# A change to a kernel

A Trainium2 kernel in raw Bass. Each change is traced through the code before it is run; then its result is given, and at the end why.

## The inputs

From the reference program:

~~~python
kernel_name = 'mk_adaln_d2_jaxref_r8_0a8568'
~~~

The reference program's inputs, by name, type and shape:

~~~text
L0_attn_x: float32 [8, 512, 128]
L0_attn_ddlerp_w: float32 [128, 128]
L0_attn_mix_r: float32 [128]
L0_attn_mix_k: float32 [128]
L0_attn_mix_v: float32 [128]
L0_attn_mix_g: float32 [128]
L0_attn_mix_w: float32 [128]
L0_attn_r_w: float32 [128, 128]
L0_attn_k_w: float32 [128, 128]
L0_attn_v_w: float32 [128, 128]
L0_attn_g_w: float32 [128, 128]
L0_attn_w_w: float32 [128, 128]
L0_attn_out_w: float32 [128, 128]
L0_attn_gn_weight: float32 [128]
L0_attn_gn_bias: float32 [128]
L0_ffn_ln_scale: float32 [128]
L0_ffn_ln_bias: float32 [128]
L0_ffn_gate_w: float32 [8, 128]
L0_ffn_Wg: float32 [8, 128, 256]
L0_ffn_Wu: float32 [8, 128, 256]
L0_ffn_Wd: float32 [8, 256, 128]
L0_ffn_sWg: float32 [128, 256]
L0_ffn_sWu: float32 [128, 256]
L0_ffn_sWd: float32 [256, 128]
L0_c: float32 [8, 128]
L0_wmod: float32 [128, 768]
L1_attn_pos_emb: float32 [1024, 128]
L1_attn_global_memory: float32 [1, 64, 128]
L1_attn_conv_w: float32 [128, 128, 4]
L1_attn_conv_b: float32 [128]
L1_attn_gate_w: float32 [256, 128]
L1_attn_gate_b: float32 [128]
L1_attn_out_w: float32 [128, 128]
L1_attn_out_b: float32 [128]
L1_ffn_Wgate: float32 [128, 8]
L1_ffn_bgate: float32 [8]
L1_ffn_W1: float32 [8, 128, 256]
L1_ffn_b1: float32 [8, 256]
L1_ffn_W2: float32 [8, 128, 256]
L1_ffn_b2: float32 [8, 256]
L1_ffn_Wg: float32 [8, 256, 256]
L1_ffn_bg: float32 [8, 256]
L1_ffn_Wl: float32 [8, 256, 256]
L1_ffn_bl: float32 [8, 256]
L1_ffn_W3: float32 [8, 256, 128]
L1_ffn_b3: float32 [8, 128]
L1_c: float32 [8, 128]
L1_wmod: float32 [128, 768]
~~~

## The kernel

This version passes the check below. Parts that the changes do not touch are left out, as marked.

~~~python
from contextlib import ExitStack
import concourse.bass as bass
from concourse import mybir
F32 = mybir.dt.float32
I32 = mybir.dt.int32
U32 = mybir.dt.uint32
ALU = mybir.AluOpType
ACT = mybir.ActivationFunctionType
AX = mybir.AxisListType.X
P = 128
NB, T = 8, 512
NT = T // P
H, DH = 16, 8
E, F = 8, 256
FC = F // P
# ... lines 16 to 18 left out
NHG = H // HG
CAP = NB * T + P
MAXB = 2 * NB * T // P + E
YPAD = 2 * NB * T
ROW = P + 2
# ... lines 24 to 38 left out
def build(nc, io):
    nc.disable_value_cache = True
    with ExitStack() as ctx:
# ... lines 42 to 52 left out
        b12 = sb("b12", [P, E, 2 * F])
        wrep = b12[:, 0:4, :].rearrange("p a n -> p (a n)").rearrange("p (i j n) -> p i j n", i=2, j=DH)
# ... lines 55 to 61 left out
        gatetmp = sb("gatetmp", [P, E])
        rbias = sb("rbias", [P, 2, E])
        wsh = sb("wsh", [P, 2 * F])
        wshd = sb("wshd", [P, FC, P])
        w0uv = sb("w0uv", [P, E, 2 * F])
        w0d = sb("w0d", [P, E, FC, P])
        w12 = sb("w12", [P, E, 2 * F])
        wgl = sb("wgl", [P, E, FC, 2 * F])
        w1d = sb("w1d", [P, E, FC, P])
        bgl = w0uv
        b3 = w0d[:, 0:4, :, :].rearrange("p a c n -> p (a c) n")
        posT = sb("posT", [P, T])
        convw = sb("convw", [P, 4, P])
        gwT = sb("gwT", [P, 2, P])
        wo1 = sb("wo1", [P, P])
        outb = sb("outb", [1, P])
        ones1 = sb("ones1", [1, P])
        gtT = sb("gtT", [P, 2 * G])
        x = sb("x", [P, NT, P])
        X = x[:, :, :]
        xh = sb("xh", [P, NT, P])
        hh = sb("hh", [P, 2, T])
        acc, h2T = hh[:, 0, :].rearrange("p (t d) -> p t d", t=NT), hh[:, 1, :]
        pay = sb("pay", [P, 2, NT, ROW])
        h2 = pay[:, 0, :, 0:P]
        stats, mv = sb("stats", [P, NT, 6]), sb("mv", [P, NT, 2])
        veps, rstd = sb("veps", [P, NT]), sb("rstd", [P, NT])
        nhalf = sb("nhalf", [P, NT])
        hT = sb("hT", [P, T + 1])
        rows = sb("rows", [P, 12, T])
        dT, tT, eT, aT_, bT_, xr, xv, kS, dec, gs, tg, y1 = (rows[:, i, :] for i in range(12))
        gm = [w0uv[:, 4 * i:4 * i + 4, :].rearrange("p a (c k) -> p (a c) k", k=2 * G) for i in range(2)]
        w0d_rows = w0d[:, :, :, :].rearrange("p a c n -> p (a c n)").rearrange("p (a n) -> p a n", n=T)
        lgT = [rows[:, 3:5, :], w0d_rows[:, 0:2, :]]
        oT = w0d_rows[:, 2, :]
        xhf = w0d_rows[:, 3, :].rearrange("p (t d) -> p t d", t=NT)
        h2T1 = rows[:, 8, :]
        xTs = [hT[:, 1:T + 1], wsh[:, :]]
        xf = wa0[:, 0:NT, :]
        statsf, mvf = sb("statsf", [P, NT, 6]), sb("mvf", [P, NT, 2])
        vepsf, rstdf = sb("vepsf", [P, NT]), sb("rstdf", [P, NT])
        mgb = wa0[:, NT, :]
        eT2 = rows[:, 9:11, :].rearrange("p a (c k) -> p a c k", c=HG)
# ... lines 105 to 112 stand in the diff
        late = wgl[:, :, :, :].rearrange("p e c n -> p (e c) n")
        xrs, xvs = (xr, late[:, 0, :]), (xv, late[:, 1, :])
        kSs, decs = (kS, late[:, 2, :]), (dec, late[:, 3, :])
        gss = (gs, late[:, 4, :])
        sq, accS = late[:, 5, :], late[:, 6, :]
        xa, xha, xd, on = (late[:, i, :].rearrange("p (t d) -> p t d", t=NT) for i in range(7, 11))
        mgd = late[:, 11, 0:P]
        s_sb = late[:, 12:14, :]
        a_sb = late[:, 14:16, :]
        xins = (sb("xin", [P, 2, HB, ROW])[:, :, :, :],
                region[:, 5:8, :].rearrange("p a n -> p (a n)")[:, 0:2 * HB * ROW].rearrange("p (h k n) -> p h k n", h=2, k=HB))
        bxT = rows[:, 0:2, :]
        bS = rows[:, 2:6, :]
        bZ = rows[:, 6:8, :].rearrange("p a (c n) -> p (a c) n", c=2)
        bT = rows[:, 8:10, :].rearrange("p a (c n) -> p (a c) n", c=2)
        bO = rows[:, 10:12, :].rearrange("p a (c n) -> p (a c) n", c=2)
        bG = region[:, 0:2, :].rearrange("p a (c n) -> p (a c) n", c=2)
        bYs = tuple(r.rearrange("p h (k d) -> p h k d", k=HB) for r in (region[:, 2:4, :], hh[:, :, :]))
        bYb = region[:, 4, :].rearrange("p (k d) -> p k d", k=HB)
        gnr = sb("gnr", [P, 3, NT * H])
        owg = sb("owg", [P, P])
        obg = sb("obg", [1, P])
        lg = sb("lg", [P, NT, E])
        srt, ex = sb("srt", [P, NT, E]), sb("ex", [P, NT, E])
        idx = sb("idx", [P, NT, E], U32)
        idxf = sb("idxf", [P, NT, E])
        rsm = sb("rsm", [P, 6, NT])
        oh = sb("oh", [P, 2, NT, E])
        msum = sb("msum", [P, NT, E])
        base = sb("base", [P, NT + 1, E])
        pos = sb("pos", [P, NT, E])
        slotf = sb("slotf", [P, 2, NT])
        slot = sb("slot", [P, 2, NT], U32)
        dcur = sb("dcur", [P, 2, NT])
        tnb = sb("tnb", [1, 3, E])
        tnbi = sb("tnbi", [1, E], I32)
        tcmp = region[0:1, 6:8, :].rearrange("p a n -> p (a n)")[:, 0:MAXB * E].rearrange("p (j e) -> p j e", e=E)
        tf = sb("tf", [1, 4, MAXB])
        tab = sb("tab", [1, 2, MAXB], I32)
        padrow = sb("padrow", [1, E], I32)
        vaug = [sb(f"vaug{i}", [P, NT, H, DH + 1]) for i in range(2)]
        gaug = [sb(f"gaug{i}", [P, H, DH + 1]) for i in range(2)]
        eG = hh[:, :, :].rearrange("p a (h k) -> p a h k", h=HG)
        eL = sb("eL", [P, 2, HG, P])[:, :, :, :]
        eS = (eG, eL)
# ... lines 158 to 164 stand in the diff
                 "b_uv b_su b_a b_y b_acc b_x c_x0 st_x0 st_x1 st_xf load_f load_k load_bias load_a load_b0 load_d st_a a_ac f_x pad load_b "
                 "m_tab q_m q_p q_f scattered pay_free copied "
                 "c_xh1 c_tr c_hT c_xT c_conv c_comp c_gaug_t c_gaug c_gm c_xm c_va_t c_va "
                 "c_S c_mx c_sub c_exp c_tr2 c_ev c_pv c_rec c_nrm c_ntr c_nev c_gate c_tm c_dl c_mix c_oT c_owg "
                 "c_proj c_x c_xh2 c_h2p c_h2T c_lg r1 r1d r1x r1t r1w "
                 "c_h2").split()
        M_NAMES = "ld00 ld01 ld10 ld11 sc00 sc01 sc10 sc11 tin xT up s z tz zT dn s2 g o to oT out yb y".split()
        names += [f"load_y{b}" for b in range(NB // 2)]
        names += ["m_" + n for n in M_NAMES]
        class Semaphores(dict):
            def __missing__(self, name):
                assert name in names, name
                self[name] = sem(name)
                return self[name]
        S = Semaphores()
        R_STEPS = (19, 18)
        ROUTE_BANK = (6, 2)
        block = ctx.enter_context(nc.Block())
        def bc(ap, n, axis):
            ap = ap.unsqueeze(axis)
            shape = list(ap.shape)
            shape[axis] = n
            return ap.to_broadcast(shape)
# ... lines 188 to 194 stand in the diff
                 (w12[:, :, :], io["w12"]), (w1d[:, :, :, :], io["w1d"]),
                 (io["slots"][E * CAP:E * CAP + E * P, :], io["padrows"][E * P:2 * E * P, :])]
        rows_of = lambda ap: ap.rearrange("b (t p) d -> b p t d", p=P)
        xsrc, xres = rows_of(io["x"]), rows_of(io["xres"])
        yres = io["y"][0:YPAD, :].rearrange("(b t p k) d -> b p t k d", b=NB, t=NT, k=2)
        xall = region[:, NB:2 * NB, :].rearrange("p b (t d) -> p b t d", t=NT)
        gball = w0d[:, 4:8, :, :].rearrange("p a c n -> p (a c) n")
        yall = wgl[:, :, :, :].rearrange("p b c (t d) -> p b (c t d)", d=P).rearrange("p b (t k d) -> p b t k d", t=NT, k=2)
        xout = io["out"].rearrange("b (t p) d -> b p t d", p=P)
        SCAT = 2 * NT * 16
        TAB_STEPS, Q_STEPS, MOD_STEPS = 17, 12, 6
        SCALE = float(DH) ** -0.5
        NU = NT * 2 * NHG
        STEP_OF, total_steps = {}, 0
        for u in range(NU):
            total_steps += 1 if (u // NHG) % 2 == 0 else 2
            STEP_OF[u] = total_steps
        def score_bank(u):
            return (0, 1, 7)[u % NU % 3]
        def steps(b, u):
            return b * total_steps + STEP_OF[u] if u >= 0 else (b - 1) * total_steps + STEP_OF[u + NU]
        def attention_rows(eng, front, step):
            front(0, 0)
            step(0, 0, True, False, True)
            with eng.Fori(0, NB // 2 - 1) as g:
                step(g * 2 + 1, 1, True, True, True)
                step(g * 2 + 2, 0, True, True, True)
            step(NB - 1, 1, True, True, False)
            step(NB, 0, False, True, False)
        def passes(eng, l, body):
            with eng.Fori(0, PASSES // 2) as i:
                body(i * 2 + l * PASSES, i, 0, False)
                body(i * 2 + (l * PASSES + 1), i, 1, False)
            body((l + 1) * PASSES - 1, PASSES // 2, 0, True)
        def experts_of(engine, l, g):
            n = (g - l * PASSES) * 2 * HB
            ap = tab[0:1, 1, n:n + 2 * HB] if isinstance(n, int) else tab[0:1, 1, bass.ds(n, 2 * HB)]
            return nc.values_load_multi_w_load_instructions(ap, engines=[engine], min_val=0, max_val=E - 1)[1]
        def uses(l, i, p):
            return i + l * ((PASSES + 1) // 2 - p)
        def blk(ap, l, g, h, k):
            n = (g - l * PASSES) * 2 * HB + h * HB + k
            return ap[:, n:n + 1] if isinstance(n, int) else ap[:, bass.ds(n, 1)]
        TICKS = 2 * DH
        def recurrent_rows(eng, front, step):
            front(0, 0)
            step(0, 0, True, False, True, False)
            step(1, 1, True, True, True, False)
            step(2, 0, True, True, True, True)
            with eng.Fori(1, NB // 2 - 1) as g:
                step(g * 2 + 1, 1, True, True, True, True)
                step(g * 2 + 2, 0, True, True, True, True)
            step(NB - 1, 1, True, True, False, True)
            step(NB, 0, False, True, False, True)
            step(NB + 1, 1, False, False, False, True)
        def settled(eng):
            eng.sem_inc(S["settled"], 1)
        def pad_rows(eng, engine, e0):
            rows_ = nc.values_load_multi_w_load_instructions(padrow[0:1, e0:e0 + E // 2], engines=[engine], min_val=0,
                                                             max_val=(E - 1) * CAP + NB * T)[1]
            for e in range(e0, e0 + E // 2):
                eng.dma_start(io["slots"][bass.ds(rows_[e - e0], P), :], io["padrows"][e * P:(e + 1) * P, :]).then_inc(S["pad"], 16)
        @block.sync
# ... lines 258 to 270 stand in the diff
                sp.wait_ge(S["pad"], (l + 1) * E * 16)
                def load_half(g, p, h):
                    n = (g - l * PASSES) * 2 * HB + h * HB
                    ap = tab[0:1, 0, n:n + HB] if isinstance(n, int) else tab[0:1, 0, bass.ds(n, HB)]
                    r = nc.values_load_multi_w_load_instructions(ap, engines=[mybir.EngineType.SP], min_val=0,
                                                                 max_val=E * CAP + (E - 1) * P)[1]
                    for k in range(HB):
                        sp.dma_start(xins[p][:, h, k, :], io["slots"][bass.ds(r[k], P), :]).then_inc(S[f"m_ld{p}{h}"], 16)
                def load_next(g, i, p):
                    for h in range(2):
                        sp.wait_ge(S[f"m_sc{p}{h}"], uses(l, i, p) * 16 * HB)
                        settled(sp)
                        load_half(g, p, h)
                for p in range(2):
# ... lines 285 to 291 stand in the diff
                load_next((l + 1) * PASSES - 1, PASSES // 2, 0)
            def all_scattered(l):
                for p in range(2):
                    for h in range(2):
                        sp.wait_ge(S[f"m_sc{p}{h}"], uses(l + 1, 0, p) * 16 * HB)
            def one(ap, b):
                return ap[b:b + 1] if isinstance(b, int) else ap[bass.ds(b, 1)]
# ... lines 299 to 305 stand in the diff
                    settled(sp)
                    load_a(i + 1)
                if prev2:
                    sp.dma_start(xd, one(xres, i - 2).squeeze(0)).then_inc(S["load_d"], 16)
                    sp.dma_start(mgd, one(io["mods"][0, :, M_GB * P:(M_GB + 1) * P], i - 2).squeeze(0).partition_broadcast(P)).then_inc(S["load_d"], 16)
                if prev:
                    sp.dma_start(X, one(xsrc, i - 1).squeeze(0)).then_inc(S["load_b0"], 16)
                    sp.dma_start(mrow[:, :, :].rearrange("p k d -> p (k d)"),
                                 one(io["mods"][0, :, :], i - 1).squeeze(0).partition_broadcast(P)).then_inc(S["load_b0"], 16)
                if prev2:
                    sp.wait_ge(S["b_x"], (i - 2) * 2 + 2)
                    settled(sp)
                    sp.dma_start(one(xres, i - 2).squeeze(0), xd).then_inc(S["st_x0"], 16)
                    sp.wait_ge(S["st_x0"], (i - 2) * 16 + 16)
                    settled(sp)
                if prev:
                    sp.wait_ge(S["a_h2"], (i - 1) * 2 + 2)
                    settled(sp)
                    sp.dma_start(one(xres, i - 1).squeeze(0), X).then_inc(S["st_a"], 16)
# ... lines 325 to 333 stand in the diff
                sp.dma_start(yin, one(yres, b).squeeze(0)).then_inc(S["load_f"], 16)
                sp.dma_start(mgb, one(io["mods"][0, :, M_GB * P:(M_GB + 1) * P], b).squeeze(0).partition_broadcast(P)).then_inc(S["load_f"], 16)
            def store_front(b):
                sp.wait_ge(S["c_x0"], b * 3 + 3)
                settled(sp)
                sp.dma_start(one(xres, b).squeeze(0), xf).then_inc(S["st_xf"], 16)
                sp.wait_ge(S["st_xf"], b * 16 + 16)
                settled(sp)
            def front(b, p):
                load_front(b)
                store_front(b)
            def step(i, p, units, prev, nxt):
                if nxt:
                    sp.wait_ge(S["c_xh1"], i * NT + NT)
                    settled(sp)
                    load_front(i + 1)
                if prev:
                    sp.dma_start(X, one(xres, i - 1).squeeze(0)).then_inc(S["load_k"], 16)
                    sp.dma_start(mrow[:, :, :].rearrange("p k d -> p (k d)"),
                                 one(io["mods"][1, :, :], i - 1).squeeze(0).partition_broadcast(P)).then_inc(S["load_k"], 16)
                if nxt:
                    store_front(i + 1)
                if prev:
                    sp.wait_ge(S["c_h2"], (i - 1) * 2 + 2)
                    settled(sp)
                    sp.dma_start(one(xres, i - 1).squeeze(0), X).then_inc(S["st_x1"], 16)
                    sp.wait_ge(S["st_x1"], (i - 1) * 16 + 16)
# ... lines 361 to 367 stand in the diff
            for b in range(NB):
                sp.dma_start(yall[:, b, :, :, :], yres[b]).then_inc(S[f"load_y{b // 2}"], 16)
            for b in range(NB):
                sp.wait_ge(S["f_x"], b * 3 + 3)
                sp.dma_start(xout[b], xall[:, b, :, :]).then_inc(S["stored"], 16)
            sp.wait_ge(S["stored"], NB * 16)
        Xf = X.rearrange("p t d -> p (t d)")
        @block.vector
        def _(v):
            V = nc.vector
            def ln_stats(src, s, b, stats=stats, mv=mv):
                for t in range(NT):
                    V.bn_stats(stats[:, t, :], src[:, t, :]).then_inc(S[s], 1)
                v.wait_ge(S[s], b * 8 + 4)
                settled(v)
                for t in range(NT):
                    V.bn_aggr(mv[:, t, :], stats[:, t, :]).then_inc(S[s], 1)
                v.wait_ge(S[s], b * 8 + 8)
            def router(layer, b, eps, half):
                s = S[f"r{layer}"]
                n = [0]
                def link(ins, wait=True):
                    n[0] += 1
                    ins.then_inc(s, 1)
                    if wait:
                        v.wait_ge(s, b * R_STEPS[layer] + n[0])
                if half == 1:
                    n[0] = R_STEPS[layer] - 6
                    weights(layer, b, eps, link)
                    assert n[0] == R_STEPS[layer], n[0]
                    return
                ps = bank[ROUTE_BANK[layer]][:, 0:NT * E].rearrange("p (t e) -> p t e", e=E)
                v.wait_ge(S["a_lg" if layer == 0 else "c_lg"], b + 1)
                if layer == 0:
                    v.wait_ge(S["a_rs3"], 2 * b + 2)
                    link(V.tensor_tensor(lg[:, :, :], ps, bc(rstd[:, :], E, 2), ALU.mult))
                    link(V.tensor_tensor(lg[:, :, :], lg[:, :, :], bc(rbias[:, 0, :], NT, 1), ALU.add))
                else:
                    link(V.tensor_tensor(lg[:, :, :], ps, bc(rbias[:, 1, :], NT, 1), ALU.add))
                settled(v)
                for t in range(NT):
                    link(V.max(srt[:, t, :], lg[:, t, :]), wait=t == NT - 1)
                settled(v)
# ... lines 411 to 449 left out
            def start_counts():
                V.tensor_copy(base[:, 0, :], consts[:, C_BASE:C_BASE + E]).then_inc(S["prep_q"], 1)
                V.tensor_copy(dcur[:, :, :].rearrange("p k t -> p (k t)"), consts[:, C_DST:C_DST + 2 * NT]).then_inc(S["prep_q"], 1)
# ... lines 453 to 464 left out
                link(V.tensor_scalar(tnbi[:, :], nbf, P - 1.0, None, ALU.add))
                link(V.tensor_scalar(tnbi[:, :], tnbi[:, :], 7, None, ALU.logical_shift_right))
                link(V.tensor_copy(nbf, tnbi[:, :]))
                link(V.memset(one, 1.0))
                link(V.tensor_tensor_scan(out=cum, data0=one, data1=nbf, initial=0.0, op0=ALU.mult, op1=ALU.add))
                link(V.tensor_tensor(tcmp, bc(blk, E, 2), bc(cum, MAXB, 1), ALU.is_ge))
                link(V.tensor_reduce(ej, tcmp, axis=AX, op=ALU.add))
                link(V.tensor_tensor(tcmp, tcmp, bc(nbf, MAXB, 1), ALU.mult))
                link(V.tensor_reduce(sj, tcmp, axis=AX, op=ALU.add))
                link(V.tensor_tensor(sj, blk, sj, ALU.subtract))
                link(V.tensor_scalar(sj, sj, float(P), None, ALU.mult))
                link(V.scalar_tensor_tensor(out=rj, in0=ej, scalar=float(CAP), in1=sj, op0=ALU.mult, op1=ALU.add))
                link(V.tensor_scalar(mj, ej, E - 1.0, None, ALU.min))
                link(V.tensor_copy(tab[:, 0, :], rj))
                link(V.tensor_copy(tab[:, 1, :], mj))
                assert n[0] == TAB_STEPS
            def experts(l):
                def m(x):
                    return S["m_" + x]
                def first(h):
                    for k in range(HB):
                        n = g * 2 * HB + h * HB + k
                        if l == 1:
                            v.wait_ge(m("up"), n + 1)
                            V.tensor_tensor(bS[:, k, :], bank[k][:, :], b12[:, bass.ds(ex_of[h][k], 1), :].squeeze(1), ALU.add).then_inc(m("s"), 1)
                            v.wait_ge(m("s"), n - L1 + 1)
                            V.tensor_tensor(bZ[:, k, :], bS[:, k, 0:F], bS[:, k, F:2 * F], ALU.mult).then_inc(m("z"), 1)
                        else:
                            v.wait_ge(m("g"), n + 1)
                            V.tensor_tensor(bZ[:, k, :], bG[:, k, :], bank[k][:, F:2 * F], ALU.mult).then_inc(m("z"), 1)
                def second(h):
                    v.wait_ge(S["load_bias"], 32)
                    for k in range(HB + 1):
                        n = g * 2 * HB + h * HB + k
                        if k < HB:
                            v.wait_ge(m("dn"), n - L1 + 1)
                            V.tensor_tensor(bS[:, k, :], bank[k][:, :], bgl[:, bass.ds(ex_of[h][k], 1), :].squeeze(1), ALU.add).then_inc(m("s2"), 1)
                        if k:
                            v.wait_ge(m("g"), n)
                            V.tensor_tensor(bO[:, k - 1, :], bG[:, k - 1, :], bS[:, k - 1, F:2 * F], ALU.mult).then_inc(m("o"), 1)
                def last(h):
                    for k in range(HB):
                        n = g * 2 * HB + h * HB + k
# ... lines 508 to 513 stand in the diff
                def body(g_, i, p, last_):
                    nonlocal g, ex_of
                    g = g_
                    if l == 0:
                        first(0)
                        first(1)
                    else:
                        ex = experts_of(mybir.EngineType.DVE, l, g)
                        ex_of = (ex[:HB], ex[HB:])
                        first(0)
                        second(0)
                        first(1)
                        last(0)
                        second(1)
                        last(1)
                g = ex_of = None
                passes(v, l, body)
            def add_experts(b, sem_, X, gate, yin=yin):
                y = yin[:, :, 0, :]
                V.tensor_tensor(y, y, yin[:, :, 1, :], ALU.add).then_inc(S[sem_], 1)
                v.wait_ge(S[sem_], 3 * b + 1)
                V.tensor_tensor(y, y, bc(gate, NT, 1), ALU.mult).then_inc(S[sem_], 1)
                v.wait_ge(S[sem_], 3 * b + 2)
                V.tensor_tensor(X, X, y, ALU.add).then_inc(S[sem_], 1)
                v.wait_ge(S[sem_], 3 * b + 3)
            v.wait_ge(S["load_w"], 16 * len(loads))
            V.memset(nhalf[:, :], -0.5).then_inc(S["prep_v"], 1)
            V.memset(ones1[:, :], 1.0).then_inc(S["prep_v"], 1)
            V.memset(hT[:, 0:1], 0.0).then_inc(S["prep_v"], 1)
            for i in range(2):
                V.memset(vaug[i][:, :, :, :], 1.0).then_inc(S["prep_v"], 1)
                V.memset(gaug[i][:, :, :], 1.0).then_inc(S["prep_v"], 1)
            for i, (w, m) in enumerate(((W_K, V_MIXK), (W_G, V_MIXG), (W_W, V_MIXW))):
                V.tensor_scalar(wmix[:, i, :], wa0[:, w, :], vecs[:, m:m + 1], None, ALU.mult).then_inc(S["prep_v"], 1)
            for i, w in enumerate((W_R, W_V)):
                for j in range(DH):
                    src = wa0[:, w, :].rearrange("p (h c) -> p h c", c=DH)[:, :, j]
                    V.tensor_copy(wrep[:, i, j, :].rearrange("p (h c) -> p h c", c=DH), bc(src, DH, 2)).then_inc(S["prep_v"], 1)
            V.tensor_scalar(gnv[:, 0:2], vecs[:, V_GNW:V_GNB + 1], 0.5, None, ALU.mult).then_inc(S["prep_v"], 1)
            V.tensor_scalar(gnv[:, 2:3], vecs[:, V_GATEB:V_GATEB + 1], 0.5, None, ALU.mult).then_inc(S["prep_v"], 1)
            V.tensor_copy(lnb_bc, vecs[:, V_LNB:V_LNB + 1].to_broadcast([P, P])).then_inc(S["prep_v"], 1)
            V.tensor_scalar(gatetmp[:, :], gate0[:, :], vecs[:, V_LNS:V_LNS + 1], None, ALU.mult).then_inc(S["prep_v"], 1)
            start_counts()
            v.wait_ge(S["small_mm"], 1)
            V.tensor_tensor(gatec[:, 0, :], gatetmp[:, :], bank[7][:, 0:E], ALU.subtract).then_inc(S["small_ev"], 1)
            V.tensor_copy(rbias[:, 0, :], bank[7][:, E:2 * E]).then_inc(S["small_ev"], 1)
            mT = bank[7][:, 64:64 + 8 * NB].rearrange("p (l k b) -> p l k b", l=2, k=4)
            V.tensor_copy(modT[:, :, 0:4:2, :], mT[:, :, 0:4:2, :]).then_inc(S["small_ev"], 1)
            V.tensor_scalar(modT[:, :, 1:4:2, :], mT[:, :, 1:4:2, :], 1.0, None, ALU.add).then_inc(S["small_ev"], 1)
            for l in range(2):
                v.wait_ge(S["mod_mm"], l + 1)
                V.tensor_copy(mods[:, l, :, :], bank[l][0:NB, :].rearrange("b (k d) -> b k d", k=4)).then_inc(S["mod_ev"], 1)
            v.wait_ge(S["mod_ev"], 2)
            V.tensor_scalar(mods[:, :, M_CB, :], mods[:, :, M_CB, :], 1.0, None, ALU.add).then_inc(S["mod_done"], 1)
            v.wait_ge(S["mod_done"], 1)
            V.tensor_scalar(msg, mods, 0.0, 2.0, ALU.is_ge, ALU.mult).then_inc(S["mod_done"], 1)
            V.scalar_tensor_tensor(out=mab, in0=mods, scalar=-1.0, in1=mods, op0=ALU.mult, op1=ALU.max).then_inc(S["mod_done"], 1)
            v.wait_ge(S["mod_done"], 3)
            V.tensor_scalar(mab, mab, 0.25, None, ALU.max).then_inc(S["mod_done"], 1)
            v.wait_ge(S["mod_done"], 4)
            for k in (M_GA, M_GB):
                V.scalar_tensor_tensor(out=mods[:, :, k, :], in0=msg[:, :, k, :], scalar=-1.0, in1=mab[:, :, k, :], op0=ALU.add,
                                       op1=ALU.mult).then_inc(S["mod_done"], 1)
            v.wait_ge(S["mod_done"], MOD_STEPS)
            v.wait_ge(S["prep_q"], 2)
            def stats_first(b):
                v.wait_ge(S["load_a"], 16 * b + 16)
                ln_stats(xa, "ln1_st", b, statsf, mvf)
# ... lines 582 to 607 left out
                V.tensor_tensor(kv[:, j % 2, :], kSs[p], bank[3][:, :], ALU.mult).then_inc(S["a_kv"], 1)
# ... lines 609 to 711 left out
            v.wait_ge(S["prep_q"], 4)
# ... lines 713 to 725 left out
            def unit_max(b, u):
                src = (u // NHG) % 2
                ps = bank[score_bank(u)][:, :].rearrange("p (h k) -> p h k", h=HG)
                v.wait_ge(S["c_S"], b * NU + u + 1)
                if src == 0:
# ... lines 731 to 734 left out
            def less_max(b, u, first):
                src = (u // NHG) % 2
                ps = bank[score_bank(u)][:, :].rearrange("p (h k) -> p h k", h=HG)
                parts = [(0, P, 0, P)] if src == 0 else [(0, WIN, 0, WIN), (WIN, P, WIN, P)]
                v.wait_ge(S["c_mx"], steps(b, u))
                last = max(w for w in range(-NU, u) if (w % NU // NHG) % 2 == src and w % 2 == u % 2)
                if last >= 0 or not first:
                    v.wait_ge(S["c_tr2"], b * NU + last + 1)
                for (p0, p1, k0, k1) in parts:
                    V.tensor_tensor(eS[src][p0:p1, u % 2, :, k0:k1], ps[p0:p1, :, k0:k1],
# ... lines 745 to 817 left out
            V.memset(eL, 0.0).then_inc(S["prep_v"], 1)
            v.wait_ge(S["prep_v"], 31)
# ... lines 820 to 822 left out
            v.wait_ge(S["load_x"], 16 * (1 + NB))
# ... lines 824 to 827 left out
        def _(p):
            G_ = nc.gpsimd
            def ln_scale(s_stats, s_rs, b, veps=veps, mv=mv, rstd=rstd):
                p.wait_ge(S[s_stats], 8 * b + 8)
                settled(p)
# ... lines 833 to 836 left out
            def normalise(s_xh, b, xh=xh, x=x, mv=mv, rstd=rstd):
                for t in range(NT):
                    if t == 0:
                        settled(p)
                    G_.tensor_scalar(xh[:, t, :], x[:, t, :], mv[:, t, 0:1], rstd[:, t:t + 1], ALU.subtract,
                                     ALU.mult).then_inc(S[s_xh], 1)
            def scatter(l, b, k):
# ... lines 844 to 848 left out
                settled(p)
                for t in range(NT):
                    p.indirect_dma_start(io["slots"], bass.IndirectOffsetOnAxis(ap=slot[:, k, t:t + 1], axis=0),
# ... lines 852 to 855 left out
            def results(l):
                def body(g, i, par, last):
                    for h in range(2):
                        for k in range(HB):
                            p.wait_ge(S["m_y"], g * 2 * HB + h * HB + k + 2)
                            settled(p)
                            p.indirect_dma_start(io["y"], bass.IndirectOffsetOnAxis(ap=xins[par][:, h, k, P + 1:P + 2].bitcast(U32), axis=0),
                                                 bYs[par][:, h, k, :], None).then_inc(S[f"m_sc{par}{h}"], 16)
                passes(p, l, body)
            p.wait_ge(S["mod_done"], MOD_STEPS)
            p.sem_inc(S["pay_free"], 1)
            def norm_first(b):
                ln_scale("ln1_st", "ln1_rs", b, vepsf, mvf, rstdf)
                normalise("a_xh1", b, xha, xa, mvf, rstdf)
            def decay(b, p_):
                p.wait_ge(S["a_tz"], b + 1)
                settled(p)
# ... lines 873 to 913 left out
            def local_keys(b, q, half):
                p.wait_ge(S["c_xT"], b + 1)
                settled(p)
# ... lines 917 to 952 left out
        def _(a):
            A = nc.scalar
            a.wait_ge(S["load_w"], 16 * len(loads))
            for l in range(2):
                A.activation(siluc[:, l, :], cT[:, l, :], ACT.Silu).then_inc(S["silu_c"], 1)
            a.wait_ge(S["small_ev"], 4)
            a.wait_ge(S["prep_v"], 30)
# ... lines 960 to 1032 left out
            def experts(l):
# ... lines 1034 to 1050 left out
                def weigh(h, k):
# ... lines 1052 to 1055 left out
                    src = bank[7][:, k * P:(k + 1) * P] if l == 0 else bYb[:, k, :]
                    A.activation(bY[:, h, k, :], src, ACT.Copy, scale=xin[:, h, k, P:P + 1]).then_inc(m("y"), 1)
# ... lines 1058 to 1121 left out
            def exps(b, u):
                src = (u // NHG) % 2
                parts = [(0, P, 0, P)] if src == 0 else [(0, WIN, 0, WIN), (WIN, P, WIN, P)]
                a.wait_ge(S["c_sub"], steps(b, u))
                for (p0, p1, k0, k1) in parts:
                    e_ = eS[src][p0:p1, u % 2, :, k0:k1]
# ... lines 1128 to 1182 left out
        def _(t_):
# ... lines 1184 to 1186 left out
            def transposes(out_bank, src):
                for t in range(NT):
                    ins = nc.tensor.transpose(out_bank[:, tile(t)], src[:, t, :], ident)
                return ins
            def project(out, src, layer):
                for t in range(NT):
                    ins = M(out[:, tile(t)], src[:, tile(t)], owg[:, :], start=True, stop=layer == 0)
# ... lines 1194 to 1205 left out
            t_.wait_ge(S["load_w"], 16 * len(loads))
            t_.wait_ge(S["prep_v"], 30)
            t_.wait_ge(S["silu_c"], 2)
# ... lines 1209 to 1214 left out
            ins.then_inc(S["small_mm"], 1)
            for l in range(2):
                M(bank[l][0:NB, 0:3 * P], siluc[:, l, :], wmod[:, l, 2 * P:5 * P], start=True, stop=True)
                M(bank[l][0:NB, 3 * P:4 * P], siluc[:, l, :], wmod[:, l, 5 * P:6 * P], start=True, stop=True).then_inc(S["mod_mm"], 1)
            t_.wait_ge(S["mod_done"], MOD_STEPS)
            t_.wait_ge(S["small_ev"], 4)
# ... lines 1221 to 1259 left out
            def up(b, c):
                M(bank[(0, 2)[c]][:, :], wsh[:, tile(c)], h2T, start=True, stop=True)
                M(bank[(1, 5)[c]][:, :], wsh[:, F + c * P:F + (c + 1) * P], h2T, start=True, stop=True).then_inc(S["b_uv"], 1)
            def step(i, p, units, prev, nxt, prev2):
                a, b, c, q = i + 1, i - 1, i - 2, 1 - p
                for t in range(TICKS):
# ... lines 1266 to 1272 left out
                    if prev2:
# ... lines 1274 to 1283 left out
                        if t == 4:
                            t_.wait_ge(S["q_f"], (c + 1) * Q_STEPS)
                            t_.wait_ge(S["b_a"], c * FC + FC)
                            for k in range(NT):
                                for f in range(FC):
                                    ins = M(bank[6][:, tile(k)], a_sb[:, f, tile(k)], wshd[:, f, :], start=f == 0, stop=f == FC - 1)
# ... lines 1290 to 1315 left out
            def experts(l):
                def m(x):
                    return S["m_" + x]
                def num(h, k):
                    return g * 2 * HB + h * HB + k
                def inputs_T(h):
                    q = par ^ (h // 2)
                    x_ = xins[q]
                    t_.wait_ge(m(f"ld{q}{h % 2}"), (uses(l, i + (h // 2) * par, q) + 1) * 16 * HB)
                    for k in range(HB):
                        ins = nc.tensor.transpose(bank[4][:, tile(k)], x_[:, h % 2, k, 0:P], ident)
                    ins.then_inc(m("tin"), 1)
                def up(h, k):
                    if k == 0:
                        if h == 0:
                            ex = experts_of(mybir.EngineType.PE, l, g)
                            ex_of[0], ex_of[1] = ex[:HB], ex[HB:]
                        t_.wait_ge(m("xT"), 2 * g + h + 1)
                    w = (w0uv if l == 0 else w12)[:, bass.ds(ex_of[h][k], 1), :].squeeze(1)
                    if h and l == 0:
                        t_.wait_ge(m("z"), num(h, k) - HB + 1)
                    if h and l == 1:
                        t_.wait_ge(m("s2"), num(h, k) - L1 - HB + 1)
                    M(bank[k][:, :], bxT[:, h, tile(k)], w, start=True, stop=True).then_inc(m("up"), 1)
                def turn(h, k, src, s_in, s_out, s_free):
                    n = num(h, k) - (L1 if s_in == "o" else 0)
                    t_.wait_ge(m(s_in), n + 1)
                    if k >= 2:
                        t_.wait_ge(m(s_free), n - 1)
                    for c in range(FC):
                        ins = nc.tensor.transpose(bank[5 + k % 2][:, tile(c)], src[:, k, tile(c)], ident)
                    ins.then_inc(m(s_out), 1)
                def second(h, k):
                    t_.wait_ge(m("zT"), num(h, k) + 1)
                    for c in range(FC):
                        ins = M(bank[k][:, :], bT[:, k, tile(c)], wgl[:, bass.ds(ex_of[h][k], 1), c, :].squeeze(1), start=c == 0, stop=c == FC - 1)
                    ins.then_inc(m("dn"), 1)
                def out(h, k):
                    t_.wait_ge(m("zT" if l == 0 else "oT"), num(h, k) - l * L1 + 1)
                    if k == 0:
                        t_.wait_ge(m("y" if l == 0 else "yb"), num(h, 0) - l * L1 + 1)
                    w = w0d if l == 0 else w1d
                    for c in range(FC):
# ... lines 1359 to 1364 stand in the diff
                def z_turn(*hk):
                    for h, k in hk:
                        turn(h, k, bZ, "z", "tz", "zT")
                def body(g_, i_, p, last):
                    nonlocal g, i, par
                    g, i, par = g_, i_, p
                    if l == 0:
                        ups(0)
                        inputs_T(1)
                        z_turn((0, 0), (0, 1))
                        out(0, 0)
                        z_turn((0, 2))
                        up(1, 0)
                        out(0, 1)
                        z_turn((0, 3))
                        up(1, 1)
                        out(0, 2)
                        up(1, 2)
                        out(0, 3)
                        up(1, 3)
                        if not last:
                            inputs_T(2)
                        z_turn((1, 0), (1, 1))
                        out(1, 0)
                        z_turn((1, 2))
                        out(1, 1)
                        z_turn((1, 3))
                        out(1, 2)
                        out(1, 3)
                    else:
                        def middle(h):
                            z_turn((h, 0), (h, 1))
                            second(h, 0)
                            z_turn((h, 2))
                            second(h, 1)
                            z_turn((h, 3))
                            second(h, 2)
                            second(h, 3)
                        def end(h):
                            turn(h, 0, bO, "o", "to", "oT")
                            turn(h, 1, bO, "o", "to", "oT")
                            out(h, 0)
                            turn(h, 2, bO, "o", "to", "oT")
# ... lines 1408 to 1440 left out
            def scores(b, p, u, first):
                t, src, hg = u // (2 * NHG), (u // NHG) % 2, u % NHG
# ... lines 1443 to 1446 left out
                if src == 0:
# ... lines 1448 to 1455 left out
            def turn(b, u, first):
                src = (u // NHG) % 2
# ... lines 1458 to 1460 left out
                for h in range(HG):
                    ins = nc.tensor.transpose(bank[3 + u % 2][:, tile(h)], eS[src][:, u % 2, h, :], ident)
                ins.then_inc(S["c_tr2"], 1)
            def values(b, p, u):
                t, src, hg = u // (2 * NHG), (u // NHG) % 2, u % NHG
                t_.wait_ge(S["c_ev"], b * NU + u + 1)
                for h in range(HG):
                    head = hg * HG + h
                    o = (src * H + head) * (DH + 1)
                    val = gaug[p][:, head, :] if src == 0 else vaug[p][:, t, head, :]
# ... lines 1471 to 1535 left out
def kernel(**inputs):
# ... lines 1537 to 1566 left out
    ins["wsh"] = C(np.concatenate([v["L0_ffn_sWg"], v["L0_ffn_sWu"]], axis=1))
    ins["wshd"] = C(v["L0_ffn_sWd"].reshape(FC, P, P).transpose(1, 0, 2))
    ins["w0uv"] = C(np.concatenate([v["L0_ffn_Wg"], v["L0_ffn_Wu"]], axis=2).transpose(1, 0, 2))
    ins["w0d"] = C(v["L0_ffn_Wd"].reshape(E, FC, P, P).transpose(2, 0, 1, 3))
    ins["w12"] = C(np.concatenate([v["L1_ffn_W1"], v["L1_ffn_W2"]], axis=2).transpose(1, 0, 2))
    ins["wgl"] = C(np.concatenate([v["L1_ffn_Wg"], v["L1_ffn_Wl"]], axis=2).reshape(E, FC, P, 2 * F).transpose(2, 0, 1, 3))
    ins["w1d"] = C(v["L1_ffn_W3"].reshape(E, FC, P, P).transpose(2, 0, 1, 3))
    ins["b12"] = C(np.concatenate([v["L1_ffn_b1"], v["L1_ffn_b2"]], axis=1))
    ins["bgl"] = C(np.concatenate([v["L1_ffn_bg"], v["L1_ffn_bl"]], axis=1))
    ins["b3"] = C(v["L1_ffn_b3"])
# ... lines 1577 to 1583 left out
    io = {n: nc.dram_tensor("in_" + n, a.shape, F32, kind="ExternalInput").ap() for n, a in ins.items()}
    io["out"] = nc.dram_tensor("out_x", (NB, T, P), F32, kind="ExternalOutput").ap()
    io["xres"] = nc.dram_tensor("xres", (NB, T, P), F32, kind="Internal").ap()
    io["mods"] = nc.dram_tensor("mods", (2, NB, 4 * P), F32, kind="Internal").ap()
    io["slots"] = nc.dram_tensor("slots", (E * CAP + E * P, ROW), F32, kind="Internal").ap()
    io["y"] = nc.dram_tensor("y", (YPAD + 2 * E * P, P), F32, kind="Internal").ap()
    build(nc, io)
    r = run_bass_kernel_spmd(nc, [{"in_" + n: a for n, a in ins.items()}], core_ids=[0])
    return r.results[0]["out_x"]
~~~

## The check

Each version is built for the chip and then run in the instruction-level simulator with its race detector on. The run must end, and the outputs must be finite and agree with the reference within bounds. A version can fail by a data race, a semaphore race, a deadlock, NaN or inf, wrong values, a read of memory that it has not written, or a refusal by the build. The simulator fills memory that was never written with NaN and refuses most reads of bytes that still belong to an earlier tile.

## Change 1, to the kernel above

~~~diff
--- before.py
+++ after.py
@@ -105,8 +105,8 @@
         region = sb("region", [P, H, T])
         xm = [region[:, 8 * i:8 * i + 8, :].rearrange("p a (c k) -> p (a c) k", k=2 * P) for i in range(2)]
         yin = rows[:, 6:8, :].rearrange("p a n -> p (a n)").rearrange("p (t k d) -> p t k d", t=NT, k=2)
-        mods = region[0:NB, 0:4, :].rearrange("b (l x) n -> b l x n", l=2)[:, :, 0, :].rearrange("b l (k d) -> b l k d", k=4)
-        msg, mab = region[0:NB, 8:10, :].rearrange("b l (k d) -> b l k d", k=4), region[0:NB, 10:12, :].rearrange("b l (k d) -> b l k d", k=4)
+        mods = region[0:NB, 8:12, :].rearrange("b (l x) n -> b l x n", l=2)[:, :, 0, :].rearrange("b l (k d) -> b l k d", k=4)
+        msg, mab = region[0:NB, 0:2, :].rearrange("b l (k d) -> b l k d", k=4), region[0:NB, 2:4, :].rearrange("b l (k d) -> b l k d", k=4)
         wmod = region[:, 12:15, :].rearrange("p a t -> p (a t)").rearrange("p (l n) -> p l n", l=2)
         lnb_bc = region[:, 15, 0:P]
         kv, st, rS, pr = (region[:, 2 * i:2 * i + 2, :] for i in range(4))
@@ -158,7 +158,7 @@
         mx = sb("mx", [P, 4, HG])
         pvn = y1[:, 0:2 * P].rearrange("p (s h c) -> p s h c", s=2, h=H)
         rec = sb("rec", [P, 2, H])
-        names = ("settled prep_q load_w load_x stored silu_c mod_mm mod_ev mod_done mod_st load_m prep_p prep_v small_mm small_ev "
+        names = ("settled prep_q load_w load_w2 load_x stored silu_c mod_mm mod_ev mod_done mod_st load_m prep_p prep_v small_mm small_ev "
                  "ln1_st ln1_rs a_xh1 a_tr a_hT a_d a_dd a_t1 a_t2 a_e a_A a_B a_xr a_xv a_k a_kS a_z a_tz a_dec a_g "
                  "a_tg a_gs a_vrep a_rrep a_kv a_scan a_rS a_pr a_acc a_sq a_gn a_on a_onT a_y1 a_owg a_y a_proj a_x "
                  "ln2_st ln2_rs a_xh2 a_h2 a_st3 a_rs3 a_h2p a_h2T a_lg r0 r_sorted r_exp "
@@ -188,7 +188,8 @@
         loads = [(consts[:, :], io["consts"]), (vecs[:, :], io["vecs"]), (cT[:, :, :], io["cT"]),
                  (wmod[:, :, :], io["wmod"]), (wa0[:, :, :], io["wa0"]), (gate0[:, :], io["gate0"]),
                  (gatec[:, 1, :], io["gate1"]), (rbias[:, 1, :], io["bgate"].partition_broadcast(P)),
-                 (wsh[:, :], io["wsh"]), (wshd[:, :, :], io["wshd"]), (w0uv[:, :, :], io["w0uv"]),
+                 (wsh[:, :], io["wsh"]), (wshd[:, :, :], io["wshd"])]
+        loads_later = [(w0uv[:, :, :], io["w0uv"]),
                  (w0d[:, :, :, :], io["w0d"]),
                  (posT[:, :], io["posT"]), (convw[:, :, :], io["convw"]), (gtT[:, G:2 * G], io["gmT"]),
                  (gwT[:, :, :], io["gwT"]), (wo1[:, :], io["wo1"]), (outb[:, :], io["outb"]),
@@ -258,13 +259,16 @@
         def _(sp):
             for dst, src in loads:
                 sp.dma_start(dst, src).then_inc(S["load_w"], 16)
+            sp.dma_start(xa, xsrc[0]).then_inc(S["load_a"], 16)
+            for dst, src in loads_later:
+                sp.dma_start(dst, src).then_inc(S["load_w2"], 16)
             sp.wait_ge(S["mod_done"], MOD_STEPS)
             sp.dma_start(io["mods"].rearrange("l b n -> b l n"), mods.rearrange("b l k d -> b l (k d)")).then_inc(S["mod_st"], 16)
             sp.wait_ge(S["mod_st"], 16)
             def load_mods(l, b):
                 sp.dma_start(mrow[:, :, :].rearrange("p k d -> p (k d)"),
                              io["mods"][l, bass.ds(b, 1), :].squeeze(0).partition_broadcast(P)).then_inc(S["load_m"], 16)
-            def blocks(l, then=()):
+            def blocks(l, loaded, then):
                 sp.wait_ge(S["m_tab"], (l + 1) * TAB_STEPS)
                 pad_rows(sp, mybir.EngineType.SP, 0)
                 sp.wait_ge(S["scattered"], (l + 1) * NB * SCAT)
@@ -285,7 +289,7 @@
                     for h in range(2):
                         load_half(l * PASSES + p, p, h)
                 for n, (dst, src) in enumerate(then):
-                    sp.dma_start(dst, src).then_inc(S["load_bias" if n < 2 else "load_x"], 16)
+                    sp.dma_start(dst, src).then_inc(S[loaded if n < 2 else "load_x"], 16)
                 with sp.Fori(1, PASSES // 2) as i:
                     load_next(i * 2 + l * PASSES, i, 0)
                     load_next(i * 2 + (l * PASSES + 1), i, 1)
@@ -299,7 +303,7 @@
             def load_a(b):
                 sp.dma_start(xa, one(xsrc, b).squeeze(0)).then_inc(S["load_a"], 16)
             def front(b, p):
-                load_a(b)
+                pass
             def step(i, p, units, prev, nxt, prev2):
                 if nxt:
                     sp.wait_ge(S["a_xh1"], i * NT + NT)
@@ -325,9 +329,7 @@
                     sp.wait_ge(S["st_a"], (i - 1) * 16 + 16)
                     settled(sp)
             recurrent_rows(sp, front, step)
-            sp.dma_start(wgl[:, :, :, :], io["wgl"]).then_inc(S["load_b"], 16)
-            sp.dma_start(b12[:, :, :], io["b12"].partition_broadcast(P)).then_inc(S["load_b"], 16)
-            blocks(0)
+            blocks(0, "load_b", [(wgl[:, :, :, :], io["wgl"]), (b12[:, :, :], io["b12"].partition_broadcast(P))])
             all_scattered(0)
             def load_front(b):
                 sp.dma_start(xf, one(xres, b).squeeze(0)).then_inc(S["load_f"], 16)
@@ -361,7 +363,7 @@
                     settled(sp)
             attention_rows(sp, front, step)
             sp.wait_ge(S["q_f"], 2 * NB * Q_STEPS)
-            blocks(1, [(bgl[:, :, :], io["bgl"].partition_broadcast(P)), (b3, io["b3"].partition_broadcast(P)),
+            blocks(1, "load_bias", [(bgl[:, :, :], io["bgl"].partition_broadcast(P)), (b3, io["b3"].partition_broadcast(P)),
                        (gball, io["mods"][1, :, M_GB * P:(M_GB + 1) * P].partition_broadcast(P))]
                       + [(xall[:, b, :, :], xres[b]) for b in range(NB)])
             all_scattered(1)
@@ -508,6 +510,7 @@
                         v.wait_ge(m("out"), g * 2 * HB + (h + 1) * HB)
                         V.tensor_tensor(bYb[:, k, :], bank[7][:, k * P:(k + 1) * P], b3[:, bass.ds(ex_of[h][k], 1), :].squeeze(1), ALU.add).then_inc(m("yb"), 1)
                 v.wait_ge(m("tab"), (l + 1) * TAB_STEPS)
+                v.wait_ge(S["load_w2"], 16 * len(loads_later))
                 if l == 1:
                     v.wait_ge(S["load_b"], 32)
                     v.sem_inc(m("yb"), 1)
@@ -1359,6 +1362,7 @@
                         ins = M(bank[7][:, tile(k)], bT[:, k, tile(c)], w[:, bass.ds(ex_of[h][k], 1), c, :].squeeze(1), start=c == 0, stop=c == FC - 1)
                     ins.then_inc(m("out"), 1)
                 t_.wait_ge(S["m_tab"], (l + 1) * TAB_STEPS)
+                t_.wait_ge(S["load_w2"], 16 * len(loads_later))
                 def ups(h):
                     for k in range(HB):
                         up(h, k)
~~~

### Trace

1. The diff, hunk by hunk.
 - `mods` moves from `region` rows 0 and 2 to rows 8 and 10 (partitions 0-7). `msg` moves to rows 0-1 and `mab` to rows 2-3.
 - A new semaphore name, `load_w2`.
 - `loads` is cut to ten entries; `loads_later` holds `w0uv`, `w0d`, `posT`, `convw`, `gtT`, `gwT`, `wo1`, `outb`, `w12`, `w1d` and the `slots` pad rows, which is 11.
 - SP issues the first `xa` load, then the later loads, before `mod_done`; `blocks` takes `loaded, then`.
 - `then` increments `loaded` for its first two entries.
 - `front` on SP no longer calls `load_a(b)`.
 - The `wgl` and `b12` loads move into `blocks(0, ...)`; `blocks(1, ...)` names `load_bias`.
 - DVE and PE `experts` each gain a wait on `load_w2`.

2. Do the moved scratch tiles collide with each other or with preparation inputs? `wmod` is rows 12-14 and `lnb_bc` row 15. `mods` takes rows 8 and 10, `msg` 0-1, `mab` 2-3, so the five are disjoint. The rearrange of rows 8:12 with `l=2` gives x=2 and index 0, hence rows 8 and 10, with the same shape as before. Operands stay on partitions 0-7, so start quadrants are unchanged.

3. Who overwrites these rows next? `kv` is rows 0-1, `st` 2-3. DVE reads `msg` and `mab` last in the two `scalar_tensor_tensor` lines, then executes `v.wait_ge(S["mod_done"], MOD_STEPS)`. The count is 1+2+1+2 = 6 = MOD_STEPS. `kv` is written by DVE after that. Pool begins with `p.wait_ge(S["mod_done"], MOD_STEPS)` and PE has the same wait. `mods` is read by an SP DMA, and rows 8 and 10 are next named by `xm[1]` in layer 1 and by `xall` at the end. SP executes `sp.wait_ge(S["mod_st"], 16)` before any of its row steps, which layer 1 depends on. The new place keeps the DMA's source away from `kv` and `st`, so delaying that DMA behind 11 loads exposes nothing.

4. Does a preparation instruction read an entry now in `loads_later`? DVE preparation reads `wa0`, `vecs`, `gate0`, `consts`: all in `loads`. The `prep_v` count before the wait for 30 is 3+4+3+16+2+1+1 = 30, none touching the later tiles. PE's module products read `siluc` and `wmod`. ACT reads `cT`. All waits use `16 * len(loads)`, now 160, and ten DMAs increment it. The hidden PE lines 1209-1214 cannot be read; `small_ev` shows their results to be gate, bias and modulation products.

5. Layer-0 rows and the later tiles. `wsh` and `wshd` (shared FFN) stay in `loads`. `w0uv` and `w0d` hold layer-0 expert weights, so their aliases `gm`, `lgT[1]`, `oT`, `xhf`, `bgl`, `b3`, `gball` can only be live afterwards. `project` has `stop=layer == 0`, which points to `outb` closing only the layer-1 group. `posT`, `convw`, `gwT`, `wo1` carry layer-1 names; their uses are mostly left out.

6. Are layer-0 experts and layer 1 ordered after the later loads? PE waits `load_w2` ≥ 16·11 = 176 before `ups`, and DVE waits the same value before `first`. Full 176 means all eleven landed: the Trainium skill (DMA page) says only the full increment shows that data has landed, and here no further DMA shares the semaphore. ACT's activations in layer 0 experts read PSUM and `xin` only. Pool and ACT in layer 1 follow semaphores that PE and DVE raise after those waits. That covers SBUF.

7. The DRAM entry: could SP read the pad rows of `slots` before they are written? `load_half` waits only on `m_tab`, `pad` and `scattered`, and in layer 0 none of these is raised behind a wait on `load_w2`. The rows are `ej*CAP + ...`, which reach E*CAP only for blocks past the total. There are 2·8·512/128 = 64 full blocks of tokens, so the real total is at least 64 and at most MAXB = 72. The initial loads take p = 0, 1: blocks 0-15, all real. A pad block has j ≥ 64, which is pass 8, loaded by `load_next((l + 1) * PASSES - 1, ...)`. That waits `m_sc` counts, raised by Pool scatters after `m_y`, after ACT, after PE's products, after PE's `load_w2` wait. The chain orders the read, and by a real dependency rather than queue order.

8. Could the pad-row write overlap the scatters or `pad_rows` writes, with no wait on `load_w2` between them? Its rows start at E*CAP. `pad_rows` ends at most at (E-1)*CAP + NB*T + P = E*CAP, since CAP = NB*T + P. Scatter targets are expert slots below that. Bytes are disjoint; `pad_rows` already runs beside scatters before the `scattered` wait.

9. The `xa` prefetch. `xa` is `late[:, 7]` in `wgl`; none of the loads touches `wgl`. `stats_first(0)` waits 16, given by this DMA. `load_a(1)` follows `a_xh1` ≥ 4 and makes 32. The empty `front` therefore loses no increment, and no second copy exists.

10. The late `wgl` and `b12` loads. Formerly issued directly after `recurrent_rows`; now after `m_tab`, `pad`, `scattered` and four `load_half` calls, so every earlier wait still precedes them. `late` serves layer 0 rows, `wrep` too. Readers: DVE in `experts(1)` waits `load_b` ≥ 32, and 2·16 = 32 arrive since n < 2 for both entries. PE's `second` reads `wgl` only after `zT`, which follows `z` from DVE after that wait. `yall` overwrites `wgl` after `all_scattered(1)`.

11. Layer 1's list: two entries on `load_bias` = 32, then `gball` and eight `xall` rows on `load_x` = 16·9, matching both waits. No cycle: SP issues the later loads without waiting, and `load_b` needs nothing from layer 1.

12. Forecast: no printed line leaves a new access unordered. The riskiest is the pad rows read of `slots`, closed by the `m_sc` wait in `load_next` together with `t_.wait_ge(S["load_w2"], 16 * len(loads_later))`. Residual risk lies in hidden preparation lines that might read a later tile early.

Verdict before the run: it passes the check (chance of passing: 82 in 100).

### Result

The version passed the check.

## Why change 1 passed

A near version failed with a data race:

~~~text
RaceCondition: Single-core race (core 0)
WRITE(region) without proper synchronization with prior op READ(region) that updates mod_st to 16, but this WRITE only waited on mod_st >= 0. The prior op is SDMA packets on HWDGE queue of SP (qSPDynamicHW) engines 0,1,2,3,4,5,6,7 (#22 on engine 0).
Prior Instruction I-75 :  SP DMACopy wait:S[mod_done]>=6 out=[dt.float32@mods_set:[[512, 8], [4096, 2], [1, 512]]] in=[dt.float32@region_set:[[8192, 8], [1024, 2], [1, 512]]] queue=qSPDynamicHW mode=Copy oob_is_err=True cce_op=AluOpType.bypass single_packet=False ant_dge_precooked=True  update:S[mod_st]+=16
[cut]
~~~

From that version to this one:

~~~diff
--- before.py
+++ after.py
@@ -106,6 +106,6 @@
         xm = [region[:, 8 * i:8 * i + 8, :].rearrange("p a (c k) -> p (a c) k", k=2 * P) for i in range(2)]
         yin = rows[:, 6:8, :].rearrange("p a n -> p (a n)").rearrange("p (t k d) -> p t k d", t=NT, k=2)
-        mods = region[0:NB, 0:4, :].rearrange("b (l x) n -> b l x n", l=2)[:, :, 0, :].rearrange("b l (k d) -> b l k d", k=4)
-        msg, mab = region[0:NB, 8:10, :].rearrange("b l (k d) -> b l k d", k=4), region[0:NB, 10:12, :].rearrange("b l (k d) -> b l k d", k=4)
+        mods = region[0:NB, 8:12, :].rearrange("b (l x) n -> b l x n", l=2)[:, :, 0, :].rearrange("b l (k d) -> b l k d", k=4)
+        msg, mab = region[0:NB, 0:2, :].rearrange("b l (k d) -> b l k d", k=4), region[0:NB, 2:4, :].rearrange("b l (k d) -> b l k d", k=4)
         wmod = region[:, 12:15, :].rearrange("p a t -> p (a t)").rearrange("p (l n) -> p l n", l=2)
         lnb_bc = region[:, 15, 0:P]
~~~

The weak place is the SP store to `io["mods"]`, whose source is `mods` in `region`. In the kernel before the change, `mods` lay in rows 0 and 2, under `kv` (rows 0-1) and `st` (rows 2-3). No row engine shows a wait on `mod_st`. The protection was indirect: SP executed `sp.wait_ge(S["mod_st"], 16)` and only then, in `front`, issued `load_a(0)`, and DVE's `stats_first` waits for `load_a`.

The change issues the first `xa` load before that store and empties `front`, so `load_a` at 16 no longer implies `mod_st` at 16. `mod_done` orders only the computation of `mods`, not the DMA's read.

The near version kept the old rows. Its message names I-75 reading `region` and a `region` write that "only waited on mod_st >= 0". The writer is cut off; it is likely one of the early row writes to `kv` or `st`.

Here `mods` sits in rows 8 and 10. The printed layer-0 views `kv`, `st`, `rS`, `pr` end at row 7. The later users of rows 8 and up, `xm[1]` and `xall`, follow SP loads issued after its `mod_st` wait. `msg` and `mab`, now in rows 0-3, are shown used only by DVE before its `MOD_STEPS` wait. The rule, from the message, is that a compute instruction's overwrite must wait for the reading DMA's completion.

On a chip. No chip run of this version is shown, and a pass in the simulator leaves that open.

The trace in hindsight. The forecast was right. Step 3 decided it, by observing that the new place "keeps the DMA's source away from `kv` and `st`". It missed why this became necessary: step 9 checks the `load_a` counts but not that the moved load used to carry the `mod_st` order. Step 12 therefore ranked the pad rows of `slots` as riskiest, while the near version's failure was on `region`.

The recounted values hold: `mod_done` 6, `prep_v` 30, ten early loads (160), eleven later loads (176), MAXB 72, `load_x` 144. Steps 4, 5, 6 and 8 lean partly on left-out preparation, use, ACT and scatter lines; the pass shows no fault there in the simulator.

To carry over. When a load is moved ahead of a semaphore wait on its issuing queue, list every buffer whose reuse was ordered only because consumers waited for that load, and check that each still has a wait or bytes of its own.
